# A change to a kernel

A Trainium2 kernel in raw Bass. Each change is traced through the code before it is run; then its result is given, and at the end why.

## The inputs

From the reference program:

~~~python
kernel_name = 'mk_conv_preact_d4_conv_nchw256_r4_29c0bb'
~~~

The reference program's inputs, by name, type and shape:

~~~text
x: float32 [16, 64, 16, 16]
L0_conv_od1_ca: float32 [16, 64]
L0_conv_od1_fs: float32 [64, 16]
L0_conv_od1_fc: float32 [64, 16]
L0_conv_od1_ff: float32 [64, 16]
L0_conv_od1_fw: float32 [64, 16]
L0_conv_od1_sp: float32 [1, 64, 3, 3]
L0_conv_od1_W: float32 [64, 64]
L0_conv_bn1_g: float32 [64]
L0_conv_bn1_b: float32 [64]
L0_conv_bn1_m: float32 [64]
L0_conv_bn1_v: float32 [64]
L0_conv_od2_ca: float32 [16, 64]
L0_conv_od2_fs: float32 [64, 16]
L0_conv_od2_fc: float32 [64, 16]
L0_conv_od2_ff: float32 [128, 16]
L0_conv_od2_fw: float32 [128, 16]
L0_conv_od2_sp: float32 [1, 64, 3, 3]
L0_conv_od2_W: float32 [128, 64]
L0_conv_bn2_g: float32 [128]
L0_conv_bn2_b: float32 [128]
L0_conv_bn2_m: float32 [128]
L0_conv_bn2_v: float32 [128]
L0_conv_proj_w: float32 [64, 128]
L0_conv_bn3_g: float32 [64]
L0_conv_bn3_b: float32 [64]
L0_conv_bn3_m: float32 [64]
L0_conv_bn3_v: float32 [64]
L0_conv_ca_w1: float32 [4, 64]
L0_conv_ca_w2: float32 [64, 4]
L0_conv_sa_w: float32 [1, 2, 7, 7]
L1_conv_Wk: float32 [64, 64]
L1_conv_bk: float32 [64]
L1_conv_Wq: float32 [64, 64]
L1_conv_bq: float32 [64]
L1_conv_Wv: float32 [64, 64]
L1_conv_bv: float32 [64]
L1_conv_Wr: float32 [64, 64]
L1_conv_br: float32 [64]
L1_conv_w_dw: float32 [64, 2]
L2_conv_W3: float32 [64, 64, 3, 3]
L2_conv_W1: float32 [64, 64]
L2_conv_b: float32 [64, 8]
L3_conv_w_qk: float32 [128, 64]
L3_conv_qk_g: float32 [128]
L3_conv_qk_b: float32 [128]
L3_conv_qk_m: float32 [128]
L3_conv_qk_v: float32 [128]
L3_conv_w_v: float32 [64, 64]
L3_conv_v_g: float32 [64]
L3_conv_v_b: float32 [64]
L3_conv_v_m: float32 [64]
L3_conv_v_v: float32 [64]
L3_conv_w_pe: float32 [64, 1, 5, 5]
L3_conv_pe_g: float32 [64]
L3_conv_pe_b: float32 [64]
L3_conv_pe_m: float32 [64]
L3_conv_pe_v: float32 [64]
L3_conv_w_proj: float32 [64, 64]
L3_conv_pr_g: float32 [64]
L3_conv_pr_b: float32 [64]
L3_conv_pr_m: float32 [64]
L3_conv_pr_v: float32 [64]
~~~

## The kernel

This version passes the check below. Parts that the changes do not touch are left out, as marked.

~~~python
from contextlib import ExitStack
import numpy as np
import concourse.bass as bass
from concourse import mybir
P = 128
C = 64
NB = 16
NP = NB // 2
W = 16
HW = W * W
CH = NP // 2
NG = NP // 2
# ... lines 13 to 15 left out
HD = C // HEADS
AREA = 4
AP_ = HW // AREA
# ... lines 19 to 25 stand in the diff
CONST = [("pairavg", 128), ("pairavg_by_out", 128), ("to_by_out", 128), ("ident", 128), ("own", 128), ("apart", 128), ("fold", 64), ("lap1", 2 * HW),
         ("lap2", 2 * HW), ("headmask", 4), ("spread", NG * 128), ("spsel", 3 * 128), ("eye4", 32)]
WEIGHT = [("ca1", 32), ("gates1", 4 * 128), ("sp1", 18), ("W1", 128),
# ... lines 29 to 33 left out
          ("qW", 128), ("kW", 128), ("vW", 128), ("pW", 128)]
BN1, BN2, BN3, BNQ, BNK, BNV, BNPE, BNPR = range(8)
PE_HALF = 8
NBN = 10
PARAM = [("g", NBN), ("b", NBN), ("m", NBN), ("v", NBN), ("bk", 1), ("br", 1), ("w0", 1), ("hb", 8), ("pe", 25), ("pe4", 10)]
def places(table):
    at, out = 0, {}
# ... lines 41 to 46 left out
HG = 4
STEPS_MORE = 13
DVE_TAPS = [(dy, dx) for dy in range(PE_ROWS, 5) for dx in range(5)]
# ... lines 50 to 52 left out
CHAIN = ([("norm", 0)] + [(n, 0) for n in ("ctx", "gate", "taps", "conv", "spread")] + [("y1",)]
         + [(n, 1) for n in ("ctx", "gate", "taps", "conv", "spread")]
         + [("y2", 0), ("y3", 0), ("y2", 1), ("y3", 1), ("mlp1",), ("mlp2",), ("h4T", 0), ("h4T", 1), ("conv7",),
            ("add", 0), ("add", 1)]
         + [("norm", 1), ("in1", 0), ("in1", 1), ("pyramid",), ("levels", 0), ("levels", 1), ("levels_T", 0),
            ("levels_T", 1), ("scores1", 0), ("scores1", 1), ("mix", 0), ("mix", 1), ("out1", 0), ("out1", 1)]
         + [("norm", 2), ("het", 0), ("het", 1)])
LAG = 3
SCHEDULE = []
for n in range(len(CHAIN) + LAG):
    if n < len(CHAIN):
        SCHEDULE.append((*CHAIN[n], 0))
    if n == CHAIN.index(("ctx", 1)):
        SCHEDULE.append(("later_weights",))
    if n >= LAG:
# ... lines 68 to 74 stand in the diff
    def __getitem__(self, at):
        t = at[self.axis]
        g = (t.start if isinstance(t, slice) else t) // NG
        local = slice(t.start - NG * g, t.stop - NG * g) if isinstance(t, slice) else t - NG * g
        return self.groups[g][at[:self.axis] + (local,) + at[self.axis + 1:]]
def program(nc, x_in, const_in, weight_in, param_in, out):
# ... lines 81 to 89 left out
    with ExitStack() as ctx:
# ... lines 91 to 94 left out
        psum = ctx.enter_context(nc.psum_tensor("psum", [P, 8 * 512], F32))
        def bank(n, a=0, b=512):
            return psum[:, n * 512 + a:n * 512 + b]
        X = sb("X", NP * HW).rearrange("p (t n) -> p t n", t=NP)
# ... lines 99 to 102 left out
        def cst(name):
            return const[:, const_at[name][0]:const_at[name][1]]
# ... lines 105 to 108 left out
        ident = cst("ident")
        K7 = wt("K7").rearrange("p (k c n) -> p k c n", k=NK, c=2)
        lap = [None, cst("lap1").rearrange("p (k n) -> p k n", k=NK), cst("lap2").rearrange("p (k n) -> p k n", k=NK)]
        hetW = wt("hetW").rearrange("p (q x o) -> p q x o", q=2, x=3)
        xn_pad = sb("xn_pad", NP * 324).rearrange("p (t y x) -> p t y x", t=NP, y=18)
        v_pad = sb("v_pad", NP * 400).rearrange("p (t y x) -> p t y x", t=NP, y=20)
        w4 = sb("w4", 2 * 5 * 32).rearrange("p (h x o) -> p h x o", h=2, x=5)
        small_bytes = [0]
        small = sb("small", 1200)
        def sm(cols):
            small_bytes[0] += cols
            assert small_bytes[0] <= 1200
            return small[:, small_bytes[0] - cols:small_bytes[0]]
        bn_s, bn_t, bn_ve = sm(NBN), sm(NBN), sm(NBN)
        half_neg = sm(NBN)
        w0br, hb_sum = sm(1), sm(1)
        stats = [sm(NP * 6).rearrange("p (t s) -> p t s", t=NP) for _ in range(4)]
        mv = [sm(NP * 2).rearrange("p (t s) -> p t s", t=NP) for _ in range(4)]
        gn_d, gn_d2, gn_ve, gn_rs, gn_nb = ([sm(NP) for _ in range(4)] for _ in range(5))
        xmean = sm(NP)
        ctx1, ctx2 = sm(NP), sm(NP)
        gate1, gate2, afw1, sa1, afw2, sa2 = (sm(n * NP).rearrange("p (k t) -> p k t", k=n) for n in (4, 6, 1, 1, 2, 2))
        hsum1, hsum3 = sm(NP), sm(NP)
        pooled, mlp_r = (sm(2 * NP).rearrange("p (s t) -> p s t", s=2) for _ in range(2))
        mlp_s, cag = sm(NP), sm(NP)
        sT = sm(2 * NK * NB).rearrange("p (c k i) -> p c k i", c=2, k=NK)
        kmax, kbias, ksum, krec = sm(NP), sm(NP), sm(NP), sm(NP)
# ... lines 136 to 141 stand in the diff
        orec = sb("orec", NT * HEADS).rearrange("p (t g h) -> p t g h", t=NP, g=4)
        AREA_COLS = 33300
        region = sb("region", AREA_COLS)
        used = [0]
        def take(cols):
            used[0] += cols
            assert used[0] <= AREA_COLS, used[0]
            return region[:, used[0] - cols:used[0]]
        def pairs(cols=HW, layout="p (t n) -> p t n", axis=1, **sizes):
# ... lines 151 to 153 left out
            return ByGroup([region[:, at:at + n].rearrange(layout, t=NG, **sizes)
# ... lines 155 to 165 left out
        taps_x = [[region[:, at:at + W * 18].rearrange("p (y x) -> p y x", y=W)
                   for at in (used[0] + W * 18 * i, AREA_COLS // 2 + used[0] + W * 18 * i)] for i in range(2)]
        used[0] += 2 * W * 18
# ... lines 169 to 187 left out
        xn3 = take(NP * HW).rearrange("p (t n) -> p t n", t=NP)
        q3, k3 = (take(2 * 512).rearrange("p (s t m) -> p s t m", s=2, t=8) for _ in range(2))
        km = take(2 * 4 * 512).rearrange("p (s t h m) -> p s t h m", s=2, t=8, h=HG)
# ... lines 191 to 194 left out
        e3T = take(NE * 512).rearrange("p (r n) -> p r n", r=NE)
        ob = take(2 * 256).rearrange("p (s a c) -> p s a c", s=2, a=2)
        acc, opp, yout = (xn_pad.rearrange("p t y x -> p (t y x)")[:, a * HW:b * HW].rearrange("p (s n) -> p s n", n=HW)
# ... lines 198 to 204 stand in the diff
        pairavg_loaded, const_loaded, param_loaded, w_early, w_late = (
            sem(n) for n in ("pairavg_loaded", "const_loaded", "param_loaded", "w_early", "w_late"))
        stored = [sem(f"stored{r}") for r in range(4)]
        v4_ready = [sem(f"v4_ready{r}") for r in range(2)]
        rows_ready = [sem(f"rows_ready{g}") for g in range(2)]
        names = ("half_ready pad_ready bn_ve_ready bn_pow_ready bias_ready bn_ready row_ready zero_ready zero3_ready diag_ready pe4_ready "
                 "xmean_ready y1_mm h1_ready y2_mm h2_ready y3_mm h3_ready max_ready mean_ready mlp1_mm mlp1_ready "
                 "mlp2_mm cag_tanh cag_ready h4_ready h4T_mm sT_part sT_ready conv7_mm map3_ready map3_mm  "
                 "k_mm  kbias_ready ek_ready ekT_mm ekT_ready xT_mm xT_ready vT_mm vT_ready qT_mm ql_ready "
# ... lines 214 to 220 stand in the diff
        (half_ready, pad_ready, bn_ve_ready, bn_pow_ready, bias_ready, bn_ready, row_ready, zero_ready, zero3_ready, diag_ready, pe4_ready,
         xmean_ready, y1_mm, h1_ready, y2_mm, h2_ready, y3_mm, h3_ready, max_ready, mean_ready, mlp1_mm, mlp1_ready,
         mlp2_mm, cag_tanh, cag_ready, h4_ready, h4T_mm, sT_part, sT_ready, conv7_mm, map3_ready, map3_mm,
         k_mm, kbias_ready, ek_ready, ekT_mm, ekT_ready, xT_mm, xT_ready, vT_mm, vT_ready, qT_mm, ql_ready,
# ... lines 225 to 231 stand in the diff
            [sem(f"{n}{i + 1}") for i in range(2)] for n in (
                "ctx_mm", "ctx_ready", "gate_mm", "gate_tanh", "gate_ready", "dyn_ready", "taps_mm", "taps_ready", "map_mm", "map_ready",
                "xs_ready"))
        lbias_ready, el_ready, elT_mm, elT_ready = ([sem(f"{n}_{g}") for g in range(2)] for n in (
            "lbias_ready", "el_ready", "elT_mm", "elT_ready"))
# ... lines 237 to 242 stand in the diff
        where = {}
        def claim(pe, key, sem_of_reader, value, kind="bulk"):
            n = ring[kind][claimed[kind] % len(ring[kind])]
            claimed[kind] += 1
            if n in reader:
                pe.wait_ge(*reader[n])
            reader[n] = (sem_of_reader, value)
            where[key] = n
            return n
        block = ctx.enter_context(nc.Block())
# ... lines 253 to 263 stand in the diff
            def context(i, g):
                _, _, ctx_src, ca, _, _ = conv_in[i]
                if i == 0:
# ... lines 267 to 270 left out
                n = claim(pe, ("ctx", i, g), ctx_ready[i], g + 1, "small")
                mm(bank(n, 0, NG)[0:32, :], wt(ca), ctx_src[:, NG * g:NG * (g + 1)], start=True, stop=True)\
                    .then_inc(ctx_mm[i], 1)
            def gates(i, g):
                _, ctx_, _, _, gates_w, n_gates = conv_in[i]
                pe.wait_ge(ctx_ready[i], g + 1)
                n = claim(pe, ("gate", i, g), gate_tanh[i], g + 1, "small")
# ... lines 278 to 281 left out
            def tap_sums(i, g):
# ... lines 283 to 285 left out
                pe.wait_ge(*((xn_ready[g], NG), (h1_ready, NG * (g + 1)))[i])
                n = claim(pe, ("taps", i, g), taps_ready[i], g + 1)
                for dy in range(3):
                    for tt in range(NG):
                        last = mm(bank(n, 0, HW)[32 * tt:32 * tt + 32, :], wsps[i][:, NG * g + tt, dy, :],
# ... lines 291 to 293 left out
            def shift_taps(i, g):
# ... lines 295 to 298 left out
                for dx in range(3):
                    for tt in range(NG):
                        rows = slice(32 * tt, 32 * tt + 32)
# ... lines 302 to 313 left out
            def y1(g):
# ... lines 315 to 321 left out
            def y2(jj, g):
# ... lines 323 to 329 left out
            def y3(jj, g):
# ... lines 331 to 371 left out
            def in1(jj, g):
                j = 2 * g + jj
                ts = (2 * j, 2 * j + 1)
                pe.wait_ge(xn_ready[g], 1 * NG + 2 * jj + 2)
# ... lines 376 to 384 left out
                for key, w, mm_sem, ready in (("qT", "Wq", qT_mm, ql_ready), ("vT", "Wv", vT_mm, vT_ready)):
# ... lines 386 to 457 left out
            def out_product(t):
                pe.wait_ge(mix_ready, t + 1)
                pe.wait_ge(q_ready, t // 2 + 1)
                n = claim(pe, ("y1out", t), x_ready[1], t + 1)
# ... lines 462 to 477 left out
                for t in (4 * g + 2 * jj, 4 * g + 2 * jj + 1):
                    context_out(t)
# ... lines 480 to 504 stand in the diff
                pe.wait_ge(v3_ready, t // 2 + 1)
                pe.wait_ge(twice_ready, 2 * (t + 1))
                n = claim(pe, ("va", t), va_ready, 2 * t + 2, kind)
# ... lines 508 to 510 left out
                last.then_inc(va_mm, 1)
            def block3_pos(j, dx):
                if dx == 0:
                    pe.wait_ge(v4_ready[j % 2], 16 * 16 * (j // 2 + 1))
                    claim(pe, ("pe", j), acc_start, 2 * j + 2, "pos")
                n = where[("pe", j)]
                for c in range(4):
                    last = mm(bank(n)[32 * c:32 * c + 32, :], w4[:, c % 2, dx, :],
                              v4[:, j % 2, c, :, :, dx:dx + W], start=(dx == 0), stop=(dx == 4),
                              tile_position=(0, 32 * c))
                if dx == 4:
                    last.then_inc(pe_mm, 1)
            def scores3(t):
                j = t // 2
                if t % 2 == 0:
                    pe.wait_ge(q3_ready, j + 1)
                    pe.wait_ge(km_ready, HG * (j + 1))
                banks = [claim(pe, ("s", 4 * t + r), ssub_ready, 4 * t + r + 1, "S") for r in range(4)]
                for a2 in range(2):
                    for c in range(2):
                        a = 4 * (t % 2) + 2 * a2 + c
                        for r in range(4):
                            rows = slice(32 * r, 32 * r + 32)
# ... lines 534 to 544 left out
            def values3(w):
# ... lines 546 to 548 left out
                if r == 0:
                    pe.wait_ge(va_ready, 2 * t + 2)
                    claim(pe, ("o", t), ob_ready, t + 1, "o")
                dst = bank(where[("o", t)])[:, 0:AREA * 72].rearrange("p (a b h e) -> p a b h e", a=2, b=2, h=HEADS)
                for a2 in range(2):
                    for hp in range(2):
                        h = 4 * hh + 2 * hp
                        at = (2 * a2 + hp) * 128
                        for c in range(2):
                            half = slice(64 * c, 64 * c + 64)
# ... lines 559 to 563 left out
            def back3(t):
                pe.wait_ge(ob_ready, t + 1)
                n = claim(pe, ("oT", t), opp_ready, t + 1, "M")
                for a2 in range(2):
                    last = tr(bank(n, a2 * 128, a2 * 128 + 128), ob[:, t % 2, a2, :], ident)
                last.then_inc(oT_mm, 1)
            def out3(t):
                pe.wait_ge(opp_ready, t + 1)
# ... lines 572 to 579 stand in the diff
                     "levels": levels1, "levels_T": levels_T, "scores1": scores1, "mix": mix1, "out1": out1, "het": het,
                     "start3": start3}
            for name, *at in SCHEDULE:
                if name in steps:
                    steps[name](*at)
            scores3(0)
            pe.wait_ge(diag_ready, 3)
            for w in range(NT + STEPS_MORE):
                t, r = divmod(w, 4)
                j, r8 = divmod(w, 8)
                if r == 0 and 1 <= t < NP:
# ... lines 591 to 595 left out
                if r == 1 and 0 <= t - 3 < NP:
                    back3(t - 3)
                if r == 3 and 0 <= t - 3 < NP:
                    out3(t - 3)
                if j + 1 < CH and r8 in (0, 2, 4):
                    block3_in(j + 1, "vkq"[r8 // 2])
                if w == 0:
                    block3_v(0, "M")
                if r8 == 6 and j + 1 < CH:
                    block3_v(2 * (j + 1), "M")
                if w == 1 or (r8 == 2 and 1 <= j < CH):
# ... lines 607 to 614 stand in the diff
            small_n = [0]
            stats_at = {}
            def step(ins):
# ... lines 618 to 633 left out
            def gn_variance(l, g):
                dve.wait_ge(gn_avg[g], l + 1)
                dve.wait_ge(gn_mv[g], NG * (l + 1))
                n = where[("gn", l, g)]
                avg = bank(n, 0, 8).rearrange("p (t s) -> p t s", t=4)
                c = slice(4 * g, 4 * g + 4)
                step(v.tensor_tensor(gn_d[l][:, c], mv[l][:, c, 0], avg[:, :, 0], ALU.subtract))
                step(v.tensor_tensor(gn_d2[l][:, c], gn_d[l][:, c], gn_d[l][:, c], ALU.mult))
                v.scalar_tensor_tensor(out=gn_ve[l][:, c], in0=gn_d2[l][:, c], scalar=GN_EPS, in1=avg[:, :, 1],
                                       op0=ALU.add, op1=ALU.add).then_inc(gn_var[g], 1)
            def gn_coefs(l, g):
# ... lines 645 to 648 left out
                v.scalar_tensor_tensor(out=gn_nb[l][:, c], in0=avg[:, :, 0], scalar=-1.0, in1=gn_rs[l][:, c],
                                       op0=ALU.mult, op1=ALU.mult).then_inc(gn_coef[g], 1)
            def gn_apply(l, t, dst):
                dve.wait_ge(gn_coef[t // NG], l + 1)
# ... lines 653 to 655 left out
                v.tensor_scalar(dst, src, gn_rs[l][:, t:t + 1], gn_nb[l][:, t:t + 1], ALU.mult, ALU.add)\
                    .then_inc(xn_ready[t // NG], 1)
            dve.wait_ge(param_loaded, 16)
            v.tensor_scalar(bn_ve, par("v"), 1e-5, None, ALU.add).then_inc(bn_ve_ready, 1)
# ... lines 660 to 664 left out
            def norm(l, g):
                if l == 0:
# ... lines 667 to 672 left out
                    v.tensor_tensor(xmean[:, c], gn_d[0][:, c], gn_rs[0][:, c], ALU.mult).then_inc(xmean_ready, 1)
# ... lines 674 to 680 left out
                else:
                    dve.wait_ge(y1out_mm, NP)
                    later_norm(3, g, lambda t: xn3[:, t, :])
            def context(i, g):
                dve.wait_ge(ctx_mm[i], g + 1)
                v.tensor_scalar((ctx1, ctx2)[i][0:32, NG * g:NG * (g + 1)], bank(where[("ctx", i, g)], 0, NG)[0:32, :],
                                (1.0, 1.0 / HW)[i], 0.0, ALU.mult, ALU.max).then_inc(ctx_ready[i], 1)
            def gates(i, g):
                if i == 0 and g == 0:
# ... lines 690 to 692 left out
                    v.tensor_tensor(bn_t, par("b"), bn_t, ALU.subtract).then_inc(bn_ready, 1)
                    dve.wait_ge(bn_ready, 1)
                gate = (gate1, gate2)[i]
                c = slice(NG * g, NG * (g + 1))
                dve.wait_ge(gate_tanh[i], g + 1)
                v.tensor_scalar(gate[:, :, c], gate[:, :, c], 0.5, 0.5, ALU.mult, ALU.add).then_inc(gate_ready[i], 1)
                dve.wait_ge(gate_ready[i], g + 1)
                v.tensor_tensor(wsps[i][:, c, :, 0:6],
                                wt(("sp1", "sp2")[i]).rearrange("p (y o) -> p y o", y=3).unsqueeze(1).broadcast_to([P, NG, 3, 6]),
                                gate[:, 0, c].unsqueeze(2).unsqueeze(3).broadcast_to([P, NG, 3, 6]), ALU.mult)\
                    .then_inc(dyn_ready[i], 1)
                v.tensor_tensor((wd1, wd2)[i][:, c, :], wt(("W1", "W2")[i]).unsqueeze(1).broadcast_to([P, NG, 128]),
                                gate[:, 1, c].unsqueeze(2).broadcast_to([P, NG, 128]), ALU.mult)\
# ... lines 706 to 708 left out
                step(v.tensor_tensor(afw[:, :, c], gate[:, 2:2 + m, c], gate[:, 2 + m:2 + 2 * m, c], ALU.mult))
                bn = (BN1, BN2)[i]
                v.tensor_scalar(sa[:, :, c], afw[:, :, c], bn_s[:, bn:bn + 1], 0.5, ALU.mult, ALU.mult)\
                    .then_inc(dyn_ready[i], 1)
            def map_input(i, g):
                xsrc, xdst = ((xn0, xs0), (h1, hs1))[i]
                for j in (2 * g, 2 * g + 1):
                    c = slice(2 * j, 2 * j + 2)
                    dve.wait_ge(map_ready[i], 2 * j + 2)
                    dve.wait_ge(*((xn_ready[g], 2 * (j % 2) + 2), (h1_ready, 2 * j + 2))[i])
                    v.scalar_tensor_tensor(out=xdst[:, c, :], in0=sp_map[i][:, c, :], scalar=1.0,
                                           in1=xsrc[:, c, W:W + HW], op0=ALU.add, op1=ALU.mult).then_inc(xs_ready[i], 1)
            def later_weights():
# ... lines 722 to 727 stand in the diff
                j = 2 * g + jj
                dve.wait_ge(h3_ready, 2 * j + 2)
                v.tensor_reduce(pooled[:, 1, 2 * j:2 * j + 2], h3[:, 2 * j:2 * j + 2, :], X_AXIS, ALU.max)\
                    .then_inc(max_ready, 1)
            def channel_mlp1(g):
                c = slice(NG * g, NG * (g + 1))
                dve.wait_ge(h3_ready, NG * (g + 1))
                v.tensor_scalar(pooled[:, 0, c], hsum3[:, c], 1.0 / HW, None, ALU.mult).then_inc(mean_ready, 1)
# ... lines 736 to 739 left out
                v.tensor_tensor(mlp_s[0:8, c], mlp_r[0:8, 0, c], mlp_r[0:8, 1, c], ALU.add).then_inc(mlp1_ready, 1)
            def tokens4(jj, g):
                j = 2 * g + jj
                if jj == 0:
                    own = cag[:, NG * g:NG * (g + 1)]
                    dve.wait_ge(cag_tanh, g + 1)
                    v.tensor_scalar(own, own, 0.5, 0.5, ALU.mult, ALU.add).then_inc(cag_ready, 1)
                dve.wait_ge(cag_ready, g + 1)
                for t in (2 * j, 2 * j + 1):
                    v.tensor_scalar(h4[:, t, :], h3[:, t, :], cag[:, t:t + 1], None, ALU.mult).then_inc(h4_ready, 1)
                dve.wait_ge(h4T_mm, j + 1)
                src = bank(where[("h4T", j)]).rearrange("p (q k b c) -> p q k b c", q=2, k=NK, b=2)
                for ch, op in ((0, ALU.add), (1, ALU.max)):
# ... lines 753 to 756 left out
            def mean4(g):
                dve.wait_ge(sT_part, 4 * (g + 1))
                own_images = sT[:, 0, :, GB * g:GB * (g + 1)]
                v.tensor_scalar(own_images, own_images, 1.0 / C, None, ALU.mult).then_inc(sT_ready, 1)
            def add0(jj, g):
# ... lines 762 to 767 left out
                v.scalar_tensor_tensor(out=X[:, c, :].rearrange("p t n -> p (t n)"),
                                       in0=x_add[:, c, :].rearrange("p t n -> p (t n)"), scalar=0.5,
                                       in1=X[:, c, :].rearrange("p t n -> p (t n)"), op0=ALU.mult, op1=ALU.add)\
                    .then_inc(x_ready[0], 1)
# ... lines 772 to 775 left out
            def keys_max(j):
# ... lines 777 to 780 left out
                v.tensor_scalar(kbias[:, c], kmax[:, c], -1.0, par("bk"), ALU.mult, ALU.add).then_inc(kbias_ready, 1)
            def level_max(j, s):
                c = slice(2 * j, 2 * j + 2)
                if s == 0:
                    src = xn1[:, c, :]
                    dve.wait_ge(xn_ready[j // 2], 1 * NG + 2 * (j % 2) + 2)
# ... lines 787 to 791 left out
                v.tensor_scalar(lbias[s][:, c], lmax[s][:, c], -1.0, None, ALU.mult).then_inc(lbias_ready[j // 2], 1)
            def tokens(j):
                c = slice(2 * j, 2 * j + 2)
                for key, mm_sem, dst, row, ready in (("qT", qT_mm, qT, "bq_row", ql_ready), ("vT", vT_mm, vT, "bv_row", vT_ready)):
                    dve.wait_ge(mm_sem, j + 1)
                    v.tensor_tensor(dst[:, c, :, :].rearrange("p t k c -> p (t k) c"),
                                    bank(where[(key, j)]).rearrange("p (t c) -> p t c", t=4),
                                    wt(row).unsqueeze(1).broadcast_to([P, 4, 128]), ALU.add).then_inc(ready, 1)
# ... lines 800 to 814 left out
            def scores_in(t):
                dve.wait_ge(a_mm, t + 1)
                n = where[("a", t)]
                v.tensor_tensor(att[:, t, :, :], bank(n, 0, 384).rearrange("p (s c) -> p s c", s=3),
                                cst("apart").unsqueeze(1).broadcast_to([P, 3, 128]), ALU.add).then_inc(amask_ready, 1)
                v.tensor_tensor(ctxT[:, t, :], bank(n, 384, 512), cst("own"), ALU.mult).then_inc(ctxT_ready, 1)
# ... lines 821 to 824 left out
                v.scalar_tensor_tensor(out=abias[:, t, :], in0=amax[:, t, :], scalar=-1.0, in1=lrec[:, t, :],
                                       op0=ALU.mult, op1=ALU.mult).then_inc(arec_ready, 1)
            def mixing(j):
                c = slice(2 * j, 2 * j + 2)
                ts = (2 * j, 2 * j + 1)
# ... lines 830 to 846 left out
                for t in ts:
                    dve.wait_ge(cw_mm, t + 1)
                    dve.wait_ge(dve_small, at[t])
                    v.scalar_tensor_tensor(out=mix2[:, t, 0:128], in0=bank(where[("cw", t)], 0, 128),
                                           scalar=krec[:, t:t + 1], in1=mix[:, t, 0:128],
                                           op0=ALU.mult, op1=ALU.add).then_inc(mix_ready, 1)
            def add_out1(t):
                dve.wait_ge(y1out_mm, t + 1)
                v.scalar_tensor_tensor(out=X[:, t, :], in0=bank(where[("y1out", t)], 0, HW), scalar=w0br,
                                       in1=X[:, t, :], op0=ALU.add, op1=ALU.add).then_inc(x_ready[1], 1)
                gn_stats(2, t, x_ready[1], t + 1)
# ... lines 858 to 873 left out
            def out1(jj, g):
# ... lines 875 to 879 left out
            def het(jj, g):
                j = 2 * g + jj
                for t in (2 * j, 2 * j + 1):
# ... lines 883 to 888 stand in the diff
                    dve.wait_ge(zero3_ready, 7)
                src = bank(where[("va", t)]).rearrange("p (a g h d) -> p a g h d", a=AREA, g=8, h=2)
                for hh in range(2):
                    half = slice(64 * hh, 64 * hh + 64)
                    dst = va[half, 4 * t:4 * t + 4, :, :, :].rearrange("p t b (g h) e -> p t (b g) h e", h=2)
                    v.tensor_copy(dst[:, :, :, hh, 0:8], src[half, :, :, hh, :]).then_inc(va_ready, 1)
            def tap(t, i):
                dy, dx = DVE_TAPS[i]
                win = v_pad[:, t, dy:dy + W, dx:dx + W]
                a = acc[:, t % 4, :].rearrange("p (y x) -> p y x", y=W)
                if i == 0:
                    dve.wait_ge(pe_mm, t // 2 + 1)
                    q = t % 2
                    prev = bank(where[("pe", t // 2)], q * HW, (q + 1) * HW).rearrange("p (y x) -> p y x", y=W)
                    done_sem = acc_start
                else:
                    if i == 1:
                        dve.wait_ge(acc_start, t + 1)
                    else:
                        dve.wait_ge(acc_step, (ND - 1) * 2 * (t // 2) + 2 * (i - 2) + t % 2 + 1)
                    prev, done_sem = a, acc_step
                v.scalar_tensor_tensor(out=a, in0=win, scalar=pe_w[:, 5 * PE_ROWS + i:5 * PE_ROWS + i + 1], in1=prev,
                                       op0=ALU.mult, op1=ALU.add).then_inc(done_sem, 1)
# ... lines 912 to 923 left out
            def normalise(t):
# ... lines 925 to 930 left out
                v.tensor_tensor(ob[:, t % 2, :, :].rearrange("p a (b h d) -> p (a b) h d", b=2, h=HEADS), src[:, :, :, 0:8],
                                orec[:, t, :, :].unsqueeze(3).broadcast_to([P, 4, HEADS, HD]), ALU.mult)\
                    .then_inc(ob_ready, 1)
            def add_pos(t):
                dve.wait_ge(oT_mm, t + 1)
                dve.wait_ge(acc_step, (ND - 1) * 2 * (t // 2 + 1) - 1 + t % 2)
                if t >= 2:
                    dve.wait_ge(y3out_mm, t - 1)
                v.scalar_tensor_tensor(out=opp[:, t % 2, :], in0=bank(where[("oT", t)], 0, HW), scalar=bn_t[:, BNPE:BNPE + 1],
                                       in1=acc[:, t % 4, :], op0=ALU.add, op1=ALU.add).then_inc(opp_ready, 1)
            def add_out3(t):
# ... lines 942 to 945 left out
                v.scalar_tensor_tensor(out=yout[:, t % 4, :], in0=bank(where[("y3out", t)], 0, HW),
                                       scalar=bn_s[:, BNPR:BNPR + 1], in1=X[:, t, :], op0=ALU.mult, op1=ALU.add)\
                    .then_inc(yout_ready, 1)
# ... lines 949 to 955 stand in the diff
            dve.wait_ge(diag_ready, 3)
            for w in range(NT + STEPS_MORE):
                t, r = divmod(w, 4)
                j, r8 = divmod(w, 8)
                if r == 0 and 0 <= t - 2 < NP:
                    normalise(t - 2)
                if r == 0 and 0 <= t - 4 < NP:
                    add_out3(t - 4)
                if r == 2 and 0 <= t - 3 < NP:
# ... lines 965 to 973 left out
                if w in (1, 2):
                    values_in(w - 1)
                if r8 == 7 and j + 1 < CH:
# ... lines 977 to 983 stand in the diff
            a = nc.scalar
            def gates(i, g):
                act.wait_ge(gate_mm[i], g + 1)
                n_gates = (4, 6)[i]
                a.activation((gate1, gate2)[i][:, :, NG * g:NG * (g + 1)],
                             bank(where[("gate", i, g)], 0, n_gates * NG).rearrange("p (k t) -> p k t", k=n_gates),
                             ACT.Tanh, scale=0.5).then_inc(gate_tanh[i], 1)
            def taps_out(i, g):
                act.wait_ge(taps_mm[i], g + 1)
                a.activation(taps_x[i][g][:, :, 1:1 + W], bank(where[("taps", i, g)], 0, HW).rearrange("p (y x) -> p y x", y=W),
                             ACT.Copy).then_inc(taps_ready[i], 1)
            def input_gate(i, g):
                for t in range(NG * g, NG * (g + 1)):
                    act.wait_ge(map_mm[i], t + 1)
                    a.activation(sp_map[i][:, t, :], bank(where[("map", i, t)], 0, HW), ACT.Tanh,
                                 scale=0.5).then_inc(map_ready[i], 1)
            def silu1(g):
                act.wait_ge(dyn_ready[0], 3 * (g + 1))
                for t in range(NG * g, NG * (g + 1)):
                    act.wait_ge(y1_mm, t // 2 + 1)
                    q = t % 2
                    a.activation(h1[:, t, W:W + HW], bank(where[("y1", t // 2)], q * HW, (q + 1) * HW), ACT.Silu,
                                 scale=sa1[:, 0, t:t + 1], bias=bn_t[:, BN1:BN1 + 1], accum_out=hsum1[:, t:t + 1])\
                        .then_inc(h1_ready, 1)
            def silu2(jj, g):
                act.wait_ge(dyn_ready[1], 3 * (g + 1))
                for t in (4 * g + 2 * jj, 4 * g + 2 * jj + 1):
                    for b in range(2):
                        act.wait_ge(y2_mm, 2 * t + b + 1)
                        a.activation(h2[:, t, b, :], bank(where[("y2", t, b)], 0, HW), ACT.Silu,
                                     scale=sa2[:, b, t:t + 1], bias=bn_t[:, BN2:BN2 + 1]).then_inc(h2_ready, 1)
            def silu3(jj, g):
                for t in (4 * g + 2 * jj, 4 * g + 2 * jj + 1):
                    act.wait_ge(y3_mm, t + 1)
                    a.activation(h3[:, t, :], bank(where[("y3", t)], 0, HW), ACT.Silu, scale=bn_s[:, BN3:BN3 + 1],
                                 bias=bn_t[:, BN3:BN3 + 1], accum_out=hsum3[:, t:t + 1]).then_inc(h3_ready, 1)
            def het_out(jj, g):
                j = 2 * g + jj
                act.wait_ge(bias_ready, 2)
                act.wait_ge(het_mm, j + 1)
                for q in range(2):
                    a.activation(X[:, 2 * j + q, :], bank(where[("het", j)], q * HW, (q + 1) * HW), ACT.Identity, bias=hb_sum)\
                        .then_inc(x_ready[2], 1)
# ... lines 1027 to 1034 left out
            def exp_keys(j):
                act.wait_ge(kbias_ready, j + 1)
                for q in range(2):
                    t = 2 * j + q
                    a.activation(ek[:, t, :], bank(where[("k", j)], q * HW, (q + 1) * HW), ACT.Exp,
                                 bias=kbias[:, t:t + 1], accum_out=ksum[:, t:t + 1]).then_inc(ek_ready, 1)
            def copy_T(key, mm_sem, step, j, dst, ready):
                act.wait_ge(mm_sem, step + 1)
                a.activation(dst[:, :, 2 * j:2 * j + 2, :].rearrange("p k t c -> p t k c"),
                             bank(where[(*key, step)]).rearrange("p (t k c) -> p t k c", t=2, k=NK), ACT.Copy)\
                    .then_inc(ready, 1)
# ... lines 1046 to 1072 left out
            def channel_softmax(t):
                act.wait_ge(arec_ready, t + 1)
                for s in range(3):
                    last = a.activation(att[:, t, s, :], att[:, t, s, :], ACT.Exp, scale=lrec[:, t, s:s + 1],
                                        bias=abias[:, t, s:s + 1], accum_out=asum[:, t, s:s + 1])
# ... lines 1078 to 1101 left out
            def block3_q(j):
                act.wait_ge(q3_mm, j + 1)
                if j >= 2:
                    act.wait_ge(s_mm, 8 * (j - 1))
                a.activation(q3[:, j % 2, :, :].rearrange("p t m -> p (t m)"), bank(where[("q3", j)]), ACT.Identity,
                             scale=bn_s[:, BNQ:BNQ + 1], bias=bn_t[:, BNQ:BNQ + 1]).then_inc(q3_ready, 1)
            def block3_k(j):
                act.wait_ge(k3_mm, j + 1)
                a.activation(k3[:, j % 2, :, :].rearrange("p t m -> p (t m)"), bank(where[("k3", j)]), ACT.Identity,
                             scale=bn_s[:, BNK:BNK + 1], bias=bn_t[:, BNK:BNK + 1]).then_inc(k3_ready, 1)
            def block3_v(j):
                act.wait_ge(v3_mm, j + 1)
                a.activation(v_pad[:, 2 * j:2 * j + 2, 2:18, 2:18],
# ... lines 1115 to 1121 stand in the diff
                             ACT.Copy, scale=cst("headmask")[:, h:h + 1]).then_inc(km_ready, 1)
            def exp3(u):
                act.wait_ge(ssub_ready, u + 1)
                if u >= NE:
                    act.wait_ge(e3T_mm, u - NE + 1)
                a.activation(e3[:, u % NE, :], s_sub[:, u % NE, :], ACT.Exp, scale=HD ** -0.5).then_inc(e3_ready, 1)
            def probs_out(u):
                act.wait_ge(e3T_mm, u + 1)
                if u >= NE:
                    act.wait_ge(o_mm, u - NE + 1)
# ... lines 1132 to 1142 stand in the diff
                if name in steps:
                    steps[name](*at)
            for w in range(NT + 2):
                j, r8 = divmod(w, 8)
                if w >= 2:
# ... lines 1148 to 1153 stand in the diff
                    if r8 == 2:
                        block3_k(j + 1)
                    if r8 == 4:
                        block3_q(j + 1)
                    for h in {3: (0,), 4: (1,), 5: (2,), 6: (3,)}.get(r8, ()):
                        masked_keys(j + 1, h)
        @block.gpsimd
        def _(pool):
            g_ = nc.gpsimd
            g_.memset(half_neg, -0.5).then_inc(half_ready, 1)
            def zero_pads(i):
                for g in range(2):
                    ts = slice(NG * g, NG * (g + 1))
                    rows = (xn0, h1)[i][:, ts, :].rearrange("p t (y x) -> p t y x", x=W)
                    g_.memset(rows[:, :, 0:W + 2:W + 1, :], 0.0).then_inc(pad_ready, 1)
                    g_.memset(wsps[i][:, ts, :, 6:32], 0.0).then_inc(pad_ready, 1)
                    g_.memset(taps_x[i][g][:, :, 0:W + 2:W + 1], 0.0).then_inc(pad_ready, 1)
            def zero_borders():
                g_.memset(xn_pad[:, :, 0:18:17, :], 0.0).then_inc(zero_ready, 1)
                g_.memset(xn_pad[:, :, 1:17, 0:18:17], 0.0).then_inc(zero_ready, 1)
# ... lines 1174 to 1176 left out
            def gn_power(l, g):
                pool.wait_ge(gn_var[g], l + 1)
                c = slice(4 * g, 4 * g + 4)
# ... lines 1180 to 1189 left out
            g_.tensor_scalar(pe_w, par("pe"), bn_s[:, BNPE:BNPE + 1], None, ALU.mult).then_inc(diag_ready, 1)
            pool.wait_ge(diag_ready, 1)
            pool.wait_ge(const_loaded, 16)
            for h in range(2):
                c = slice(5 * h, 5 * h + 5)
                g_.tensor_scalar(pe4_w[:, c], par("pe4")[:, c], bn_s[:, PE_HALF + h:PE_HALF + h + 1], None, ALU.mult)\
                    .then_inc(pe4_ready, 1)
                pool.wait_ge(pe4_ready, h + 1)
                g_.tensor_tensor(w4[:, h, :, :], cst("eye4").unsqueeze(1).broadcast_to([P, 5, 32]),
                                 pe4_w[:, c].unsqueeze(2).broadcast_to([P, 5, 32]), ALU.mult).then_inc(diag_ready, 1)
# ... lines 1200 to 1206 stand in the diff
                pool.wait_ge(zero3_ready, 5 + hh)
                half = slice(64 * hh, 64 * hh + 64)
                ones = va[half, :, :, :, :].rearrange("p t b (g h) e -> p (t b g) h e", h=2)
                g_.memset(ones[:, :, hh, 8], 1.0).then_inc(zero3_ready, 1)
            pool.wait_ge(zero3_ready, 7)
            def shifted_input(t):
                pool.wait_ge(xn_ready[t // NG], 3 * NG + t % NG + 1)
                g_.tensor_scalar(X[:, t, :], X[:, t, :], bn_t[:, BNPR:BNPR + 1], None, ALU.add).then_inc(xt_ready, 1)
            def values_twice(j):
                pool.wait_ge(v3_ready, j + 1)
                if j:
                    pool.wait_ge(va_mm, 2 * j)
                for t in (2 * j, 2 * j + 1):
                    at = 4 * (t % 2)
                    for r in range(2):
                        g_.tensor_copy(v_twice[:, at:at + 4, r, :].rearrange("p t (y x) -> p t y x", y=4),
                                       v_pad[:, t, 2:18, 2:18].rearrange("p (t y) x -> p t y x", t=4))\
                            .then_inc(twice_ready, 1)
            values_twice(0)
            gn_power(3, 1)
            for t in range(NP):
# ... lines 1228 to 1232 left out
        def _(sp):
            def load_x(j):
                sp.dma_start(X[:, 2 * j:2 * j + 2, :], x_dram[:, 2 * j:2 * j + 2, :]).then_inc(x_loaded[j], 16)
            load_x(0)
            sp.dma_start(param, param_in).then_inc(param_loaded, 16)
            load_x(1)
            head = const_at["pairavg"][1]
            sp.dma_start(const[:, 0:head], const_in[:, 0:head]).then_inc(pairavg_loaded, 16)
            cut = weight_at["K7"][0]
            sp.dma_start(weight[:, 0:cut], weight_in[:, 0:cut]).then_inc(w_early, 16)
            load_x(2)
# ... lines 1244 to 1256 stand in the diff
                if j >= 2:
                    sp.wait_ge(pe_mm, j - 1)
                for c in range(4):
# ... lines 1260 to 1267 stand in the diff
            shifted_values(2)
            for t in range(NP):
                if t % 2 == 0 and t // 2 + 3 < CH:
                    shifted_values(t // 2 + 3)
                sp.wait_ge(yout_ready, t + 1)
                sp.dma_start(out_dram[:, t, :], yout[:, t % 4, :]).then_inc(stored[t % 4], 16)
            for r in range(4):
                sp.wait_ge(stored[r], 16 * NP // 4)
# ... lines 1276 to 1282 left out
    at, n = places(table)
# ... lines 1284 to 1289 left out
def constants():
# ... lines 1291 to 1294 left out
    def blur(ksize, sigma):
# ... lines 1296 to 1300 left out
        dy, dx = y[:, None] - y[None] + r, x[:, None] - x[None] + r
# ... lines 1302 to 1315 left out
        for dx in range(3):
# ... lines 1317 to 1333 left out
def layout(i):
# ... lines 1335 to 1353 left out
    def het_rows(p):
        outs = np.arange(p, C, 2)
        same, cross = (np.asarray(BY_GROUP)[32 * s:32 * s + 32] for s in (p, 1 - p))
        rows = np.zeros((4, 32, 3, 32), np.float32)
# ... lines 1358 to 1400 left out
~~~

## The check

Each version is built for the chip and then run in the instruction-level simulator with its race detector on. The run must end, and the outputs must be finite and agree with the reference within bounds. A version can fail by a data race, a semaphore race, a deadlock, NaN or inf, wrong values, a read of memory that it has not written, or a refusal by the build. The simulator fills memory that was never written with NaN and refuses most reads of bytes that still belong to an earlier tile. The race detector takes semaphore waits and drains, with what follows from them, as order. Queue order serves between TensorE's matmuls and transposes, except in the row-tile case below; on another engine it does not order a compute instruction's write after an earlier compute instruction's read, whatever the distance. It also counts as data races, when nothing orders them, two engines on one PSUM bank and 32-partition quadrant, reads included; two matmuls from different row tiles of one tiling mode into one bank and quadrant; and two Pool instructions in which different Q7 cores both read or both write the same 16 partitions, the cores being counted from each operand's start partition. A wait on an engine's compute instruction covers its earlier compute instructions. Most reads of SBUF or PSUM bytes last written under another tensor's name are refused, padding included.

## Change 1, to the kernel above

~~~diff
--- before.py
+++ after.py
@@ -19,7 +19,8 @@
 NT = NP * AREA
 MASKED = -1e30
 ROWS = (W + 2) * W
-ROWS_X = W * (W + 2)
+ROWS_X = (W + 2) * (W + 2)
+SPAN_X = (NG - 1) * ROWS_X + W * (W + 2)
 BY_GROUP = [16 * u + 8 * s + e for s in range(2) for u in range(4) for e in range(8)]
 BY_OUT = [2 * k + s for s in range(2) for k in range(32)]
 GN_EPS = 1e-5
@@ -68,7 +69,7 @@
         SCHEDULE.append((*CHAIN[n - LAG], 1))
 del SCHEDULE[SCHEDULE.index(("het", 0, 0)):]
 SCHEDULE += [(*step, 1) for step in CHAIN[CHAIN.index(("norm", 2)) - LAG + 1:CHAIN.index(("norm", 2))]]
-SCHEDULE += [("het", 0, 0), ("norm", 2, 1), ("het", 1, 0), ("norm", 3, 0), ("het", 0, 1), ("start3",), ("het", 1, 1)]
+SCHEDULE += [("norm", 2, 1), ("het", 0, 0), ("het", 1, 0), ("norm", 3, 0), ("start3",)]
 class ByGroup:
     def __init__(self, groups, axis):
         self.groups, self.axis = groups, axis
@@ -136,6 +137,7 @@
         lmax, lbias = ([sm(NP) for _ in range(3)] for _ in range(2))
         lsum, lrec = (sm(3 * NP).rearrange("p (t s) -> p t s", t=NP) for _ in range(2))
         pe_w, pe4_w = sm(25), sm(10)
+        km_s, km_t = sm(HG), sm(HG)
         amax, abias, asum, arec = (sm(3 * NP).rearrange("p (t s) -> p t s", t=NP) for _ in range(4))
         qmax, qsum, qrec = (sm(NP * NK * 2) for _ in range(3))
         smax = sb("smax", NT * HEADS).rearrange("p (t h) -> p t h", t=NT)
@@ -198,7 +200,7 @@
                           for a, b in ((0, 4), (4, 6), (6, 10)))
         v4 = take(2 * 4 * 2 * 320).rearrange("p (s c t y x) -> p s c t y x", s=2, c=4, t=2, y=16)
         v_twice = take(8 * 2 * AP_).rearrange("p (t r m) -> p t r m", t=8, r=2)
-        het_in = [region[:, at:at + 4 * NG * ROWS_X].rearrange("p (q t y x) -> p q t y x", q=4, t=NG, y=W)
+        het_in = [region[:, at:at + 4 * NG * ROWS_X].rearrange("p (q n) -> p q n", q=4)
                   for at in (NP * HW, used[0])]
         assert NP * HW + 4 * NG * ROWS_X <= AREA_COLS // 2 <= used[0] <= AREA_COLS - 4 * NG * ROWS_X
         x_loaded = [sem(f"x_loaded{j}") for j in range(CH)]
@@ -214,7 +216,7 @@
                  " qsub_ready qexp_ready   qsm_ready q_mm q_ready "
                  "lT_mm lT_ready l_mm  a_mm amask_ready ctxT_ready "
                  "amax_ready arec_ready att_ready cw_mm mix_ready y1out_mm  "
-                 "het_mm q3_mm q3_ready k3_mm k3_ready km_ready v3_mm v3_ready twice_ready va_mm va_ready pe_mm acc_start acc_step "
+                 "het_mm q3_mm q3_ready k3_mm k3_ready km_ready kms_ready v3_mm v3_ready twice_ready va_mm va_ready pe_mm acc_start acc_step "
                  "s_mm smax_ready ssub_ready e3_ready e3T_mm e3T_ready o_mm orec_ready ob_ready oT_mm opp_ready "
                  "y3out_mm xt_ready yout_ready dve_small").split()
         S = {n: sem(n) for n in names}
@@ -225,7 +227,7 @@
          qsub_ready, qexp_ready, qsm_ready, q_mm, q_ready,
          lT_mm, lT_ready, l_mm, a_mm, amask_ready, ctxT_ready,
          amax_ready, arec_ready, att_ready, cw_mm, mix_ready, y1out_mm,
-         het_mm, q3_mm, q3_ready, k3_mm, k3_ready, km_ready, v3_mm, v3_ready, twice_ready, va_mm, va_ready, pe_mm, acc_start, acc_step,
+         het_mm, q3_mm, q3_ready, k3_mm, k3_ready, km_ready, kms_ready, v3_mm, v3_ready, twice_ready, va_mm, va_ready, pe_mm, acc_start, acc_step,
          s_mm, smax_ready, ssub_ready, e3_ready, e3T_mm, e3T_ready, o_mm, orec_ready, ob_ready, oT_mm, opp_ready,
          y3out_mm, xt_ready, yout_ready, dve_small) = (S[n] for n in names)
         (ctx_mm, ctx_ready, gate_mm, gate_tanh, gate_ready, dyn_ready, taps_mm, taps_ready, map_mm, map_ready, xs_ready) = (
@@ -237,6 +239,10 @@
         x_ready = [sem(f"x{l}_ready") for l in range(1, 4)]
         gn_mv, gn_avg, gn_var, gn_pow, gn_coef, xn_ready = (
             [sem(f"{n}_{g}") for g in range(2)] for n in ("gn_mv", "gn_avg", "gn_var", "gn_pow", "gn_coef", "xn_ready"))
+        xn_flat = xn_pad.rearrange("p t y x -> p (t y x)")
+        def rows_from(g, q):
+            same, cross = (64 * (q // 2) + 32 * s for s in (q % 2, 1 - q % 2))
+            return [(c, (NG * g) * ROWS_X + dy * (W + 2)) for c, dy in ((same, 0), (same, 1), (same, 2), (cross, 1))]
         ring = {"bulk": [0, 1, 2, 3, 4, 5], "small": [6, 7]}
         claimed = {"bulk": 0, "small": 0}
         reader = {}
@@ -253,11 +259,11 @@
         @block.tensor
         def _(pe):
             mm, tr = nc.tensor.matmul, nc.tensor.transpose
-            def group_means(l, g):
+            def group_means(l, g, kind="small"):
                 pe.wait_ge(gn_mv[g], NG * (l + 1))
                 if l == 0:
                     pe.wait_ge(pairavg_loaded, 16)
-                n = claim(pe, ("gn", l, g), gn_coef[g], l + 1, "small")
+                n = claim(pe, ("gn", l, g), gn_coef[g], l + 1, kind)
                 mm(bank(n, 0, 8), cst("pairavg_by_out" if l == 3 else "pairavg"), mv[l][:, 4 * g:4 * g + 4, :].rearrange("p t s -> p (t s)"),
                    start=True, stop=True).then_inc(gn_avg[g], 1)
             conv_in = [(xn0, ctx1, xmean, "ca1", "gates1", 4), (h1, ctx2, hsum1, "ca2", "gates2", 6)]
@@ -480,25 +486,28 @@
             def out1(jj, g):
                 for t in (4 * g + 2 * jj, 4 * g + 2 * jj + 1):
                     out_product(t)
-            def het(jj, g):
-                j = 2 * g + jj
-                n = claim(pe, ("het", j), x_ready[2], 2 * j + 2)
+            def het(jj, g, kind="bulk"):
+                j = 2 * g + jj
+                n = claim(pe, ("het", j), x_ready[2], 2 * j + 2, kind)
                 mm(bank(n), cst("to_by_out"), X[:, 2 * j:2 * j + 2, :].rearrange("p t n -> p (t n)"), start=True, stop=False)
                 pe.wait_ge(rows_ready[g], 16 * 16)
+                rows = het_in[g].rearrange("p q (t y x) -> p q t y x", t=NG, y=W + 2)
                 for dx in range(3):
                     for q in range(4):
                         last = mm(bank(n)[32 * q:32 * q + 32, :], hetW[:, q % 2, dx, :],
-                                  het_in[g][:, q, 2 * jj:2 * jj + 2, :, dx:dx + W], start=False, stop=(dx == 2),
+                                  rows[:, q, 2 * jj:2 * jj + 2, 0:W, dx:dx + W], start=False, stop=(dx == 2),
                                   tile_position=(0, 32 * q))
                 last.then_inc(het_mm, 1)
             ring.update(S=[0, 1, 2, 3], T=[4], M=[5], pos=[6], o=[7])
             claimed.update(S=0, T=0, M=0, pos=0, o=0)
-            def block3_in(j, which):
+            def block3_in(j, which, kind="M"):
                 pe.wait_ge(xn_ready[j // 2], 3 * NG + 2 * (j % 2) + 2)
                 key, w, mm_sem, ready, v = {"q": ("q3", "qW", q3_mm, q3_ready, j + 1),
-                                            "k": ("k3", "kW", k3_mm, k3_ready, j + 1),
+                                            "k": ("k3", "kW", k3_mm, k3_ready, j),
                                             "v": ("v3", "vW", v3_mm, v3_ready, j + 1)}[which]
-                n = claim(pe, (key, j), ready, v, "M")
+                if which == "k" and j == 0:
+                    ready, v = km_ready, HG
+                n = claim(pe, (key, j), ready, v, kind)
                 mm(bank(n), wt(w), xn3[:, 2 * j:2 * j + 2, :].rearrange("p t n -> p (t n)"), start=True, stop=True)\
                     .then_inc(mm_sem, 1)
             def block3_v(t, kind):
@@ -572,8 +581,8 @@
                 n = claim(pe, ("y3out", t), yout_ready, t + 1, "M")
                 mm(bank(n, 0, HW), wt("pW"), opp[:, t % 2, :], start=True, stop=True).then_inc(y3out_mm, 1)
             def start3():
-                for which in "vkq":
-                    block3_in(0, which)
+                for which, kind in (("k", "M"), ("v", "o"), ("q", "pos")):
+                    block3_in(0, which, kind)
             steps = {"norm": group_means, "ctx": context, "gate": gates, "taps": tap_sums, "conv": shift_taps,
                      "y1": y1, "y2": y2, "y3": y3, "mlp1": channel_mlp1,
                      "mlp2": channel_mlp2, "h4T": tokens4, "conv7": conv7, "add": add0, "in1": in1, "pyramid": pyramid,
@@ -607,8 +616,10 @@
                     block3_v(2 * j + 1, "pos")
                 if j < CH and 3 <= r8 < 8:
                     block3_pos(j, r8 - 3)
-                if w == 1:
-                    group_means(3, 1)
+                if w in (2, 3):
+                    het(w - 2, 1, "o")
+                if w == 4:
+                    group_means(3, 1, "M")
         @block.vector
         def _(dve):
             v = nc.vector
@@ -722,6 +733,8 @@
                 dve.wait_ge(w_late, 16)
                 dve.wait_ge(const_loaded, 16)
                 v.tensor_tensor(w0br, par("w0"), par("br"), ALU.mult).then_inc(bias_ready, 1)
+                for at, of in ((km_s, bn_s), (km_t, bn_t)):
+                    v.tensor_scalar(at, cst("headmask"), of[:, BNK:BNK + 1], None, ALU.mult).then_inc(kms_ready, 1)
                 v.tensor_reduce(hb_sum, par("hb"), X_AXIS, ALU.add).then_inc(bias_ready, 1)
                 v.tensor_tensor(wr_s, wt("Wr"), wt("w0_row"), ALU.mult).then_inc(row_ready, 1)
             def pool_max(jj, g):
@@ -883,6 +896,12 @@
                     gn_stats(3, t, x_ready[2], t + 1)
                 if jj:
                     gn_aggr(3, g)
+            def first_keys():
+                dve.wait_ge(kms_ready, 2)
+                dve.wait_ge(k3_mm, 1)
+                for h in range(HG):
+                    v.tensor_scalar(km[:, 0, :, h, :], bank(where[("k3", 0)]).rearrange("p (t m) -> p t m", t=8),
+                                    km_s[:, h:h + 1], km_t[:, h:h + 1], ALU.mult, ALU.add).then_inc(km_ready, 1)
             def values_in(t):
                 dve.wait_ge(va_mm, t + 1)
                 if t == 0:
@@ -949,7 +968,7 @@
             steps = {"norm": norm, "ctx": context, "gate": gates, "spread": map_input,
                      "later_weights": later_weights, "y3": pool_max, "mlp1": channel_mlp1, "h4T": tokens4,
                      "conv7": mean4, "add": add0, "in1": in1, "levels": levels1, "scores1": scores1, "mix": mix1,
-                     "out1": out1, "het": het}
+                     "out1": out1, "het": het, "start3": first_keys}
             for name, *at in SCHEDULE:
                 if name in steps:
                     steps[name](*at)
@@ -977,7 +996,9 @@
                     values_in(2 * (j + 1))
                 if r8 == 3 and 1 <= j < CH:
                     values_in(2 * j + 1)
-                if w == 2:
+                if w in (3, 4):
+                    het(w - 3, 1)
+                if w == 5:
                     norm(3, 1)
         @block.scalar
         def _(act):
@@ -1115,7 +1136,7 @@
                              bank(where[("v3", j)]).rearrange("p (t y x) -> p t y x", t=2, y=W), ACT.Identity,
                              scale=bn_s[:, BNV:BNV + 1], bias=bn_t[:, BNV:BNV + 1]).then_inc(v3_ready, 1)
             def masked_keys(j, h):
-                act.wait_ge(k3_ready, j + 1)
+                act.wait_ge(k3_ready, j)
                 if j >= 2:
                     act.wait_ge(s_mm, 8 * (j - 1))
                 a.activation(km[:, j % 2, :, h, :], k3[:, j % 2, :, :],
@@ -1132,11 +1153,17 @@
                 a.activation(e3T[:, u % NE, :], bank(where[("e3T", u)]), ACT.Copy).then_inc(e3T_ready, 1)
             def start3():
                 block3_v(0)
-                block3_k(0)
                 block3_q(0)
-                for h in range(HG):
-                    masked_keys(0, h)
-            steps = {"gate": gates, "taps": taps_out, "conv": input_gate, "y1": silu1, "y2": silu2, "y3": silu3,
+            def rows_of_groups(g, blocks):
+                act.wait_ge(xn_ready[g], 3 * NG)
+                for q in blocks:
+                    for s, (c, at) in enumerate(rows_from(g, q)):
+                        act.dma_start(het_in[g][32 * s:32 * s + 32, q, 0:SPAN_X], xn_flat[c:c + 32, at:at + SPAN_X])\
+                            .then_inc(rows_ready[g], 16)
+            def second_blocks(l, g):
+                if l == 2:
+                    rows_of_groups(g, (2, 3))
+            steps = {"norm": second_blocks, "gate": gates, "taps": taps_out, "conv": input_gate, "y1": silu1, "y2": silu2, "y3": silu3,
                      "mlp2": channel_gate, "conv7": spatial_gate, "in1": in1, "pyramid": pyramid_out,
                      "levels": levels1, "levels_T": levels_T, "scores1": scores1, "het": het_out, "start3": start3}
             for name, *at in SCHEDULE:
@@ -1148,6 +1175,8 @@
                     probs_out(w - 2)
                 if w < NT:
                     exp3(w)
+                if w in (2, 3):
+                    het_out(w - 2, 1)
                 if j + 1 < CH:
                     if r8 == 0:
                         block3_v(j + 1)
@@ -1200,7 +1229,7 @@
             for name, *at in SCHEDULE:
                 if name == "norm" and at[0] in (1, 2):
                     gn_power(*at)
-            pool.wait_ge(x_ready[1], NP)
+            pool.wait_ge(xn_ready[1], 3 * NG)
             g_.memset(va.rearrange("p t b h e -> p (t b h e)"), 0.0).then_inc(zero3_ready, 1)
             gn_power(3, 0)
             for hh in range(2):
@@ -1244,13 +1273,11 @@
             load_x(3)
             sp.dma_start(const[:, head:const_n], const_in[:, head:const_n]).then_inc(const_loaded, 16)
             sp.dma_start(weight[:, cut:weight_n], weight_in[:, cut:weight_n]).then_inc(w_late, 16)
-            def rows_of_groups(g):
+            def rows_of_groups(g, blocks):
                 sp.wait_ge(xn_ready[g], 3 * NG)
-                ts = slice(NG * g, NG * (g + 1))
-                for q in range(4):
-                    same, cross = (64 * (q // 2) + 32 * s for s in (q % 2, 1 - q % 2))
-                    for s, (c, dy) in enumerate(((same, 0), (same, 1), (same, 2), (cross, 1))):
-                        sp.dma_start(het_in[g][32 * s:32 * s + 32, q, :, :, :], xn_pad[c:c + 32, ts, dy:dy + W, :])\
+                for q in blocks:
+                    for s, (c, at) in enumerate(rows_from(g, q)):
+                        sp.dma_start(het_in[g][32 * s:32 * s + 32, q, 0:SPAN_X], xn_flat[c:c + 32, at:at + SPAN_X])\
                             .then_inc(rows_ready[g], 16)
             def shifted_values(j):
                 sp.wait_ge(v3_ready, j + 1)
@@ -1260,8 +1287,8 @@
                     for s in range(PE_ROWS):
                         sp.dma_start(v4[32 * s:32 * s + 32, j % 2, c, :, :, :],
                                      v_pad[32 * c:32 * c + 32, 2 * j:2 * j + 2, s:s + W, :]).then_inc(v4_ready[j % 2], 16)
-            rows_of_groups(0)
-            rows_of_groups(1)
+            rows_of_groups(0, (0, 1))
+            rows_of_groups(1, (0, 1))
             sp.wait_ge(x_ready[1], NP)
             shifted_values(0)
             shifted_values(1)
~~~

### Trace

1. Hunks in order.
- Constants: `ROWS_X` goes from 288 to 324, and `SPAN_X` = 3*324 + 288 = 1260 is new.
- `SCHEDULE` tail: group 1's het steps leave it, norm(2,1) comes before het(0,0), and start3 comes last.
- `km_s, km_t`: 8 columns of `small`.
- `het_in`: flat per q, 4*4*324 = 5184 columns per group (4608 before).
- `kms_ready` is a new semaphore; `xn_flat` is a new view, and `rows_from` is a new helper that returns start partitions and offsets.
- PE: `group_means`, `het` and `block3_in` take a ring kind. Key 0 is now released by `km_ready`. start3 uses banks 5, 7, 6. het for group 1 runs at w = 2, 3 on "o", and group_means(3,1) at w = 4 on "M".
- DVE: `km_s`/`km_t` in later_weights, `first_keys`, het at w = 3, 4, norm(3,1) at w = 5.
- ACT: `masked_keys` waits for j instead of j + 1, half of the row DMAs move here, het_out runs at w = 2, 3.
- Pool: the va memset waits on `xn_ready[1]`. SP keeps q = 0, 1.

2. Space. `small`: the printed `sm` calls sum to about 1101 columns with the new 8 (NK = 2), under 1200. Region: `NP * HW + 4 * NG * ROWS_X` = 2048 + 5184 = 7232 <= 16650. The other half of the assert asks `used[0]` <= 28116. Printed takes: xn3 2048, q3 and k3 2048, km 4096, ob 512, v4 5120, v_twice 1024, e3T 512*NE. Lines 191 to 194 are left out. If they hold va (32*144 = 4608) and two more NE buffers, the sum is 19456 + 1536*NE: 25600 at NE = 4, 27136 at NE = 5, and 28672 (too much) at NE = 6. NE is not printed, so a refusal remains possible and is not shown.

3. Do the flat row copies keep the right bytes? `at` = 1296*g + 18*dy. For g = 0, dy = 2, the span ends at 36 + 1260 = 1296, exactly group 0's end. For g = 1 it ends at 2592, the end of `xn_pad`. het reads `rows[:, q, 2jj:2jj+2, 0:W, dx:dx+W]`. The largest index is 3*324 + 15*18 + 17 = 1259, inside the 1260 written; columns 1260 to 1295 are never read. Image t, row y, dy is at 324t + 18(y + dy), the old content. Both names are views of one tensor, so values and written-bits hold.

4. Semaphore for rows: SP sends 2 blocks of 4, ACT 2 blocks of 4, 16 each, so 16*16 = 256 per group. PE waits for the full 256. The DMA page of the Trainium skill says only the full count shows that all data has landed, and here no smaller count is used. Both issuers wait `xn_ready[g]` >= 12 = 3*NG.

5. Can ACT block at `("norm", 2, g)`? It waits for DVE's norm(2,g), which needs PE group_means and Pool gn_power. For g = 1 the tail puts norm(2,1) first on every engine, ahead of het(0,0). No engine needs a later ACT step to finish that norm, as far as printed.

6. Overlap of het_in[0] (2048..7232) with block 3. q3 is 2048..3072, k3 3072..4096, km slot 0 4096..6144. Does `first_keys` overwrite rows still read? It waits `k3_mm` >= 1, an increment on a matmul issued after het(1,0) on PE. A wait on that instruction covers the earlier matmuls, and PE had waited for the DMAs. `block3_q(0)` is covered the same way by `q3_mm`. het_in[1] begins at `used[0]`, past every take of block 3, so postponing its reads to w = 2, 3 meets no block 3 tile.

7. xn_pad is also acc, opp, yout. The first acc write waits `pe_mm` >= 1, produced at w = 7, after PE waited for both groups' rows. opp and yout come later still. No DMA source is overwritten early.

8. New operands. `km_s` = headmask*bn_s and `km_t` = headmask*bn_t, after `const_loaded` and after DVE's `bn_ready` wait in gates(0,0). `first_keys` waits `kms_ready` 2 and computes x*km_s + km_t, equal to mask*(s*x + t). One PSUM input, SBUF output and SBUF [P,1] scalars are legal for VectorE. km[:, 0, :, h, :] has shape 8 by 64, matching bank 5 viewed t = 8.

9. Key counts. k3_ready now starts with j = 1: `block3_k(1)` raises it to 1, `masked_keys(1, h)` waits for 1, and the PE reader for k3(1) is 1. For j = 3 all are 3. km_ready has two producers, DVE (first 4) and ACT. Could ACT meet the wait for 4? ACT's first waits on `k3_mm` 2, which PE issues after its own `km_ready` >= 4. The producers are thus ordered. km slot 0 for j = 2 waits `s_mm` 8, which follows the DVE writes through PE.

10. Banks at start3. k on 5 is released by km_ready 4; v on 7 by v3_ready 1; q on 6 by q3_ready 1. At w = 0, block3_in(1,"v") waits km_ready 4, which first_keys supplies. At w = 1, `block3_v(1,"pos")` waits q3_ready 1 from ACT's start3.

11. Loop trips. w = 2: PE het(0,1) takes bank 7 after v3_ready 1; ACT w = 2 waits het_mm 3 and raises x_ready[2] to 6. w = 3: PE het(1,1) waits x_ready[2] >= 6; ACT w = 3 raises it to 8; DVE w = 3 and 4 take the stats. w = 4: PE's q claim waits k3_ready 1 (ACT w = 2), then group_means waits q3_ready 2 and gn_mv[1] 16. DVE w = 5 runs norm(3,1) with Pool's gn_power(3,1), which follows values_twice(0), needing only v3_ready 1. w = 6: block3_v(2,"M") waits gn_coef[1] 4. PE's own first wait on xn_ready[1] in block 3 is at w = 8. No cycle appears.

12. Does `values3(0)` claim "o" between those hets? If its offset were 3, it would put ob_ready 1 on bank 7 before het(1,1) and PE would stop. Its call is in lines left out. normalise(0) at w = 8 allows an offset of 4, where the claim at w = 4 waits x_ready[2] >= 8, met by ACT w = 3. This stays open.

13. Pool's va memset: `xn_ready[1]` >= 12 is reached by DVE after its own `x_ready[1]` increments, so the new wait includes the old. gn_power(2,1) precedes it, so no loop forms. X[:, 4..7] is written by het_out only after het_mm, and shifted_input waits for norm 3.

14. No printed line gives a failure. Open risks are the region assert with an unseen NE and the unseen offset of values3. The riskiest new access is DVE's write of km slot 0 over het_in[0]; `dve.wait_ge(k3_mm, 1)` closes it. The forecast is that the version passes.

Verdict before the run: it passes the check (chance of passing: 75 in 100).

### Result

The version passed the check. It also gave the right result on a Trainium2 chip.

## Why change 1 passed

A near version failed with a data race:

~~~text
PsumBankConflict: PSUM bank conflict (core 0): Activation READ(psum) and the earlier DVE READ(psum) both use PSUM bank 5, partitions 0-31, and nothing orders them: the earlier instruction is DVE instruction #364 and engine Activation is only synchronized with DVE instructions through #359.
[cut]
~~~

From that version to this one:

~~~diff
--- before.py
+++ after.py
@@ -900,5 +900,5 @@
                 dve.wait_ge(kms_ready, 2)
                 dve.wait_ge(k3_mm, 1)
-                for h in range(HG - 1):
+                for h in range(HG):
                     v.tensor_scalar(km[:, 0, :, h, :], bank(where[("k3", 0)]).rearrange("p (t m) -> p t m", t=8),
                                     km_s[:, h:h + 1], km_t[:, h:h + 1], ALU.mult, ALU.add).then_inc(km_ready, 1)
@@ -1154,7 +1154,4 @@
             def start3():
                 block3_v(0)
-                act.wait_ge(kms_ready, 2)
-                a.activation(km[:, 0, :, 3, :], bank(where[("k3", 0)]).rearrange("p (t m) -> p t m", t=8),
-                             ACT.Identity, scale=km_s[:, 3:4], bias=km_t[:, 3:4]).then_inc(km_ready, 1)
                 block3_q(0)
             def rows_of_groups(g, blocks):
~~~

The easiest place to break is PSUM bank 5, which holds `("k3", 0)`. `for h in range(HG)` gives all four head products to DVE, so one engine reads the bank. `dve.wait_ge(k3_mm, 1)` puts those reads after the matmul. `ready, v = km_ready, HG` holds the bank's next claim until all four have finished.

The near version looped over `range(HG - 1)` and let ACT read the same bank in `start3`. That block waits for `kms_ready`, which covers the scale and bias columns, not the three DVE reads. `block3_v(0)` before it waits `v3_mm`, which orders ACT after PE, since PE issues k before v. Nothing shown orders ACT against `first_keys`. The message reports that pairing: Activation READ and DVE READ on bank 5, ordered only through #359 while the earlier read is #364. It names no source line, so the pair is likely the head-3 activation and a `first_keys` product.

The deciding rule is in the message and the check, and the Trainium skill's PSUM page agrees: two engines on one bank and quadrant at once collide, reads against reads included. No run of the near version on a chip is shown.

The trace in hindsight. Step 10 came nearest to the decisive point: bank 5 is released by `km_ready` 4, and step 9 ordered the producers. Neither step asked whether a second engine reads that bank; step 14 named the km slot 0 write as riskiest instead. The numbers recount: 1101 small columns, 28116, 1259, and the 25600, 27136 and 28672 totals. Step 2 rested on a guess at lines 191 to 194 and an unseen NE; step 6 on offsets that assume xn3 starts the region; step 12 on an unseen values3 offset. The result settles that the region assert holds and that the offset does not hang.

To carry over. When the work on one PSUM tile moves to or is split over VectorE and ScalarE, check that a semaphore orders the two engines' reads of that bank and quadrant, since two reads also collide.
